# A change to a kernel

A Trainium2 kernel in Tile for eight cores. Each change is traced through the code before it is run; then its result is given, and at the end why.

## The inputs

From the reference program:

~~~python
kernel_name = 'mk_xattn_ffn_d1_seqx_r8_5b2e82'
~~~

The reference program's inputs, by name, type and shape, before any split over the cores:

~~~text
x: bfloat16 [16, 128, 128]
ctx_1024: bfloat16 [16, 128, 128]
L0_xattn_Wq: bfloat16 [128, 128]
L0_xattn_bq: bfloat16 [128]
L0_xattn_Wk: bfloat16 [128, 128]
L0_xattn_bk: bfloat16 [128]
L0_xattn_Wv: bfloat16 [128, 128]
L0_xattn_bv: bfloat16 [128]
L0_xattn_Wo: bfloat16 [128, 128]
L0_xattn_bo: bfloat16 [128]
L0_ffn_w1: bfloat16 [4, 128, 512]
L0_ffn_b1: bfloat16 [4, 512]
L0_ffn_w2: bfloat16 [4, 512, 128]
L0_ffn_b2: bfloat16 [4, 128]
L0_ffn_wr: bfloat16 [128, 4]
L0_ffn_br: bfloat16 [4]
~~~

## The kernel

This version passes the check below.

~~~python
import numpy as np
import concourse.bass as bass
import concourse.tile as tile
from concourse import mybir
from concourse.libnrt import PhysicalAddress, get_dma_mask_from_physical, logical_to_physical_core_id
BF = mybir.dt.bfloat16
F32 = mybir.dt.float32
ALU = mybir.AluOpType
ACT = mybir.ActivationFunctionType
AX = mybir.AxisListType
ET = mybir.EngineType
R8 = float(1.0 / np.sqrt(8.0))
EPS = 1e-5
def _bf16_terms(x, n):
    r = []
    for _ in range(n):
        b = np.float32(np.sqrt(max(x, 0.0)))
        b = (b.view(np.uint32) & np.uint32(0xFFFF0000)).view(np.float32)
        r.append(float(b))
        x -= float(b) ** 2
    return r
EPS3 = _bf16_terms(128 * EPS, 3)
def input_shard_spec():
    sh = (("core_a", "core_b", "hbm"), None, None)
    return {"x": sh, "ctx_1024": sh}
def _bc(ap, axis, n):
    a = ap.unsqueeze(axis)
    shape = list(a.shape)
    shape[axis] = n
    return a.broadcast_to(shape)
def kernel(tc, ins, outs):
    nc = tc.nc
    out = outs[0]
    g = lambda n: ins[n]
    with (
        tc.sbuf_pool(name="sb", bufs=1) as sb,
        tc.psum_pool(name="ps", bufs=2) as ps,
    ):
        with tc.manual_schedule(engines={ET.Activation, ET.DVE, ET.PE, ET.SP, ET.Pool}):
            o_sb = body(tc, nc, g, sb, ps)
        got = nc.dram_tensor("gathered", [8, 2, 128, 128], BF, kind="Internal")
        mark = nc.dram_tensor("mark", [1, 1], BF, kind="Internal")
        halves = [got[:, b, :, :] for b in range(2)]
        res = out[:, :, :].rearrange("(r b) s d -> b r s d", b=2)
        with tc.collective(replica_groups=[list(range(8))], shared_outs=halves, sems=2) as cc:
            for arm in tc.SwitchCoreId([ET.Pool, ET.SP]):
                rank = arm.logical % 8
                root = [logical_to_physical_core_id(arm.logical - rank + r, arm.node_id_4, trn_type="TRN2") for r in range(8)]
                to = PhysicalAddress.from_phys(root[0], node_id=arm.node_id_4)
                mask = get_dma_mask_from_physical(int(arm) % 128, root[0])
                for b in range(2):
                    cc.remote_dma(got[rank, b, :, :], o_sb[b][:], remote_sem=cc.sems[b], pid=to.pnc, routing_id=to.rid, dma_engine_mask=mask)
                if rank == 0:
                    nc.sync.dma_start(out=mark[:, :], in_=o_sb[1][0:1, 0:1])
                    for b in range(2):
                        total = sum(get_dma_mask_from_physical(p, root[0]).bit_count() for p in root)
                        cc.wait_inc(cc.sems[b], total, acquire=[halves[b]])
                        nc.sync.dma_start(out=res[b], in_=halves[b])
def body(tc, nc, g, sb, ps):
    V, S, PE, GP = nc.vector, nc.scalar, nc.tensor, nc.gpsimd
    def T(shape, name, dt=BF):
        return sb.tile(shape, dt, name=name)
    def P(tag, name, dt=F32):
        return ps.tile([128, 512 if dt == F32 else 1024], dt, name=name, tag=tag)
    def mm(o, l, r, start=False, stop=True):
        PE.matmul(o, l, r, start=start, stop=stop, skip_group_check=True)
    x_sb, c_sb = T([128, 2, 128], "x_sb"), T([128, 2, 128], "c_sb")
    wq, wk, wv, wo = (T([128, 128], n) for n in ("wq", "wk", "wv", "wo"))
    w1, w2 = T([128, 4, 512], "w1"), T([128, 4, 4, 128], "w2")
    w1r, w1c = T([128, 4, 512], "w1r"), T([128, 4, 512], "w1c")
    wr, wrr, wrd = T([128, 4], "wr"), T([128, 4], "wrr"), T([128, 4], "wrd", F32)
    wrh, wrl = T([128, 4], "wrh"), T([128, 4], "wrl")
    bqk, boc = T([128, 2], "bqk"), T([128, 1], "boc")
    bor, xb = T([128, 128], "bor"), T([128, 2, 128], "xb", F32)
    epr = T([128, 4], "epr")
    b1T = T([128, 4, 4], "b1T")
    b2p, bvp = T([128, 128], "b2p"), T([128, 128], "bvp")
    D = nc.sync.dma_start
    D(out=wq[:], in_=g("L0_xattn_Wq")[:, :])
    S.dma_start(out=c_sb[:], in_=g("ctx_1024")[:, :, :].rearrange("b s d -> s b d"))
    D(out=x_sb[:], in_=g("x")[:, :, :].rearrange("b s d -> s b d"))
    S.dma_start(out=wk[:], in_=g("L0_xattn_Wk")[:, :])
    D(out=bqk[:, 1:2], in_=g("L0_xattn_bk")[:].unsqueeze(1))
    D(out=bqk[:, 0:1], in_=g("L0_xattn_bq")[:].unsqueeze(1))
    S.preload_act_table_set("natural_log_exp_and_others")
    sh = T([128, 160], "sh")
    ident = sh[:, 15:143]
    blk = T([128, 16], "blk")
    msk = T([128, 16, 32], "msk")
    kte, kto = T([128, 2, 144], "kte"), T([128, 2, 144], "kto")
    row0 = T([128, 128], "row0")
    gb, gbp = T([128, 4, 4], "gb"), T([128, 16, 4], "gbp")
    nmk = T([128, 4, 4, 4], "nmk")
    one, cen = T([128, 4], "one"), T([128, 128], "cen")
    lg = T([128, 2, 8], "lg", F32)
    mhalf, eps, ve = T([128, 1], "mhalf", F32), T([128, 1], "eps", F32), T([128, 2], "ve", F32)
    zz = T([128, 128], "zz")
    xT2 = T([128, 2, 128], "xT2")
    V.memset(zz[:], 0.0)
    V.memset(sh[:], 0.0)
    V.memset(blk[:], 1.0)
    V.memset(msk[:], 0.0)
    V.memset(eps[:], EPS)
    V.memset(kte[:], 0.0)
    V.memset(kto[:], 0.0)
    V.memset(bvp[:], 0.0)
    V.memset(row0[:], 0.0)
    V.memset(row0[0:1, :], 1.0)
    V.memset(xT2[:], 1.0)
    GP.affine_select(out=sh[:], in_=sh[:], pattern=[[-1, 160]], compare_op=ALU.not_equal, fill=1.0, base=15, channel_multiplier=1)
    GP.affine_select(out=blk[:], in_=blk[:], pattern=[[-8, 16]], compare_op=ALU.is_ge, fill=0.0, base=0, channel_multiplier=1)
    GP.affine_select(out=blk[:], in_=blk[:], pattern=[[8, 16]], compare_op=ALU.is_ge, fill=0.0, base=7, channel_multiplier=-1)
    GP.affine_select(out=msk[:], in_=msk[:], pattern=[[-1, 16], [0, 32]], compare_op=ALU.is_ge, fill=-1.0e30, base=0, channel_multiplier=1)
    GP.memset(one[:], 1.0)
    GP.memset(nmk[:], 1.0)
    GP.affine_select(out=nmk[:], in_=nmk[:], pattern=[[1, 4], [0, 4], [-1, 4]], compare_op=ALU.not_equal, fill=0.0, base=0, channel_multiplier=0)
    GP.tensor_scalar(out=cen[:], in0=ident, scalar1=-1.0 / 128, scalar2=None, op0=ALU.add)
    blkq = T([128, 16], "blkq")
    GP.tensor_scalar(out=blkq[:], in0=blk[:], scalar1=bqk[:, 0:1], scalar2=R8, op0=ALU.mult, op1=ALU.mult)
    GP.memset(mhalf[:], -0.5)
    GP.memset(wrl[:], 0.0)
    GP.memset(lg[:], -1.0e30)
    GP.memset(b2p[:], 0.0)
    GP.memset(epr[:], 0.0)
    for i, e in enumerate(EPS3):
        GP.memset(epr[0:1, i:i + 1], e)
    D(out=wv[:], in_=g("L0_xattn_Wv")[:, :])
    w1d = g("L0_ffn_w1")[:, :, :].rearrange("e d h -> d e h")
    w1rd = g("L0_ffn_w1")[:, 127, :].unsqueeze(0).broadcast_to([128, 4, 512])
    D(out=w1[:], in_=w1d)
    D(out=bor[:], in_=g("L0_xattn_bo")[:].unsqueeze(0).broadcast_to([128, 128]))
    D(out=w1r[:, 0:2, :], in_=w1rd[:, 0:2, :])
    D(out=boc[:], in_=g("L0_xattn_bo")[:].unsqueeze(1))
    D(out=bvp[0:1, :], in_=g("L0_xattn_bv")[:].unsqueeze(0))
    D(out=w1r[:, 2:4, :], in_=w1rd[:, 2:4, :])
    D(out=wo[:], in_=g("L0_xattn_Wo")[:, :])
    with nc.allow_non_contiguous_dma("2048 biases"):
        D(out=b1T[:], in_=g("L0_ffn_b1")[:, :].rearrange("e (p j) -> p e j", j=4))
    D(out=w1c[127:128, :, :], in_=g("L0_ffn_b1")[:, :].unsqueeze(0))
    D(out=w2[:], in_=g("L0_ffn_w2")[:, :, :].rearrange("e (h j) d -> h e j d", j=4))
    D(out=wr[:], in_=g("L0_ffn_wr")[:, :])
    D(out=wrr[:], in_=g("L0_ffn_wr")[127, :].unsqueeze(0).broadcast_to([128, 4]))
    D(out=wrh[127:128, :], in_=g("L0_ffn_br")[:].unsqueeze(0))
    D(out=b2p[0:4, :], in_=g("L0_ffn_b2")[:, :])
    ws = T([128, 1], "ws", F32)
    wqc = T([128, 128], "wqc")
    V.tensor_reduce(out=ws[:], in_=wq[:], axis=AX.X, op=ALU.add)
    V.scalar_tensor_tensor(out=wqc[:], in0=ws[:].broadcast_to([128, 128]), scalar=-1.0 / 128, in1=wq[:], op0=ALU.mult, op1=ALU.add)
    cT, xT = T([128, 2, 128], "cT"), T([128, 2, 128], "xT")
    wkT, wvT, wqT = (T([128, 128], n) for n in ("wkT", "wvT", "wqT"))
    woT = T([128, 2, 128], "woT")
    st1 = T([128, 2, 6], "st1", F32)
    mv1 = T([128, 2, 2], "mv1", F32)
    ln1 = T([128, 2], "ln1", F32)
    std1, rst1 = T([128, 2], "std1", F32), T([128, 2], "rst1", F32)
    dmy = P("o", "dmy")
    def warm(n, t):
        for _ in range(n):
            mm(t[:, 384:512], zz[:], zz[:], start=True)
    warm(23, dmy)
    cT_p = P("tr", "cT_p", BF)
    for b in range(2):
        PE.transpose(cT_p[:, b * 128:(b + 1) * 128], c_sb[:, b, :], ident)
    V.tensor_copy(cT[:].rearrange("p b s -> p (b s)"), cT_p[:, 0:256])
    wq_p = P("tr", "wq_p", BF)
    PE.transpose(wq_p[:, 0:128], wqc[:], ident)
    S.copy(wqT[:], wq_p[:, 0:128])
    xT_p = P("o", "xT_p", BF)
    for b in range(2):
        PE.transpose(xT_p[:, b * 128:(b + 1) * 128], x_sb[:, b, :], ident)
    V.tensor_copy(xT[:].rearrange("p b s -> p (b s)"), xT_p[:, 0:256])
    wk_p = P("o", "wk_p", BF)
    PE.transpose(wk_p[:, 0:128], wk[:], ident)
    S.copy(wkT[:], wk_p[:, 0:128])
    for b in range(2):
        V.bn_stats(out=st1[:, b, :], in_=x_sb[:, b, :])
    q_p, k_p = [P("s", "q_p0"), P("s", "q_p1")], [P("h", "k_p0e"), P("h", "k_p0o"), P("o", "k_p1")]
    qT = T([128, 2, 128], "qT")
    warm(3, q_p[0])
    mm(q_p[0][:, 0:128], wqT[:], xT[:, 0, :], start=True)
    for i in range(2):
        mm(k_p[i][:, 0:128], wkT[:], cT[:, 0, :], start=True)
    mm(k_p[2][:, 0:128], wkT[:], cT[:, 1, :], start=True)
    mm(q_p[1][:, 0:128], wqT[:], xT[:, 1, :], start=True)
    V.tensor_scalar(out=kte[:, 0, 15:143], in0=k_p[0][:, 0:128], scalar1=bqk[:, 1:2], scalar2=None, op0=ALU.add)
    for b in range(2):
        V.bn_aggr(out=mv1[:, b, :], in_=st1[:, b, :])
    S.mul(qT[:, 0, :], q_p[0][:, 0:128], R8)
    S.activation(kto[:, 0, 14:142], k_p[1][:, 0:128], ACT.Identity, bias=bqk[:, 1:2])
    pr = [T([128, 16, 128], f"pr{b}") for b in range(2)]
    sc = [None, None]
    def qk_mul(b, r, u0, n):
        base = (kte, kto)[r][:, b, 2 * u0:2 * u0 + 128]
        src = bass.AP(tensor=base.tensor, offset=base.offset, ap=[base.ap[0], [2, n], [1, 128]])
        o = pr[b][:].rearrange("p (u r) s -> p r u s", r=2)[:, r, u0:u0 + n, :]
        V.tensor_tensor(out=o, in0=_bc(qT[:, b, :], 1, n), in1=src, op=ALU.mult)
    def qk_mm(b, r, u0, n):
        if sc[b] is None:
            sc[b] = P("s", f"sc{b}")
        for u in range(u0, u0 + n):
            w = 2 * u + r
            mm(sc[b][:, w * 16:w * 16 + 16], pr[b][:, w, :], blk[:], start=(w == 0), stop=False)
    dg = T([128, 2, 128], "dg")
    kb = T([128, 32], "kb")
    kbw = T([128, 2, 256], "kbw")
    v = T([128, 2, 128], "v")
    cbo = T([128, 1], "cbo", F32)
    def w1_sub(eng, e):
        eng.tensor_tensor(out=w1c[0:127, e, :], in0=w1[0:127, e, :], in1=w1r[0:127, e, :], op=ALU.subtract)
    def wr_sub():
        GP.tensor_tensor(out=wrd[0:127, :], in0=wr[0:127, :], in1=wrr[0:127, :], op=ALU.subtract)
        GP.tensor_copy(wrh[0:127, :], wrd[0:127, :])
        GP.tensor_tensor(out=wrl[0:127, :], in0=wrd[0:127, :], in1=wrh[0:127, :], op=ALU.subtract)
    qk_mul(0, 0, 0, 8)
    qk_mul(0, 1, 0, 4)
    kb_p = P("tr", "kb_p")
    kbw_p = P("h", "kbw_p")
    def kbw_ev(b):
        S.copy(kbw[:, b, :].rearrange("p (w h) -> p w h", h=16), kbw_p[:].rearrange("p (w b h) -> p b w h", b=2, h=16)[:, b])
    def fill(n, t):
        for _ in range(n):
            mm(t[:, 384:512], zz[:], zz[:])
    mm(kbw_p[:], ident, msk[:].rearrange("p w c -> p (w c)"), start=True, stop=False)
    S.activation(kte[:, 1, 15:143], k_p[2][:, 0:128], ACT.Identity, bias=bqk[:, 1:2])
    mm(kb_p[:, 0:16], kte[:, 0, 15:143], blkq[:], start=True, stop=False)
    mm(kb_p[:, 16:32], kte[:, 1, 15:143], blkq[:])
    S.activation(ln1[:], mv1[:, :, 1], ACT.Ln, bias=eps[:])
    S.copy(kb[:], kb_p[:, 0:32])
    S.activation(std1[:], ln1[:], ACT.Exp, scale=0.5)
    for w in range(16):
        mm(kbw_p[:, w * 32:(w + 1) * 32], sh[:, w:w + 128], kb[:], stop=(w == 15))
    S.mul(qT[:, 1, :], q_p[1][:, 0:128], R8)
    S.activation(kto[:, 1, 14:142], k_p[2][:, 0:128], ACT.Identity, bias=bqk[:, 1:2])
    V.tensor_scalar(out=dg[:, 0, :], in0=ident, scalar1=std1[:, 0:1], scalar2=None, op0=ALU.mult)
    qk_mul(0, 1, 4, 4)
    GP.tensor_tensor(out=xb[:], in0=x_sb[:], in1=_bc(bor[:], 1, 2), op=ALU.add)
    w1_sub(GP, 0)
    kbw_ev(0)
    qk_mul(1, 0, 0, 8)
    qk_mm(0, 0, 0, 8)
    S.activation(rst1[:], ln1[:], ACT.Exp, scale=-0.5)
    qk_mm(0, 1, 0, 4)
    wv_p = P("o", "wv_p", BF)
    PE.transpose(wv_p[:, 0:128], wv[:], ident)
    S.copy(wvT[:].rearrange("p (d h) -> p h d", d=8), wv_p[:, 0:128].rearrange("p (h d) -> p h d", d=8))
    qk_mm(0, 1, 4, 4)
    mm(sc[0][:, 0:256], dg[:, 0, :], kbw[:, 0, :], stop=False)
    kbw_ev(1)
    qk_mm(1, 0, 0, 8)
    nm = T([128, 2, 16], "nm")
    a = [T([128, 16, 16], f"a{b}") for b in range(2)]
    ash = [T([128, 16, 16], f"ash{b}") for b in range(2)]
    def maxes(b):
        V.tensor_reduce(out=nm[:, b, :], in_=sc[b][:, 0:256].rearrange("p (w h) -> p h w", w=16), axis=AX.X, op=ALU.max, negate=True)
        mm(sc[b][:, 0:256], ident, _bc(nm[:, b, :], 1, 16))
        S.activation(a[b][:].rearrange("p w h -> p (w h)"), sc[b][:, 0:256], ACT.Exp, scale=rst1[:, b:b + 1])
    def shifts(b):
        for h in range(2):
            ap_ = P("tr", f"ash_p{b}{h}")
            for w in range(8 * h, 8 * h + 8):
                c = (w - 8 * h) * 16
                mm(ap_[:, c:c + 16], sh[:, 30 - w:158 - w], a[b][:, w, :], start=(c == 0), stop=(c == 112))
            S.copy(ash[b][:, 8 * h:8 * h + 8, :].rearrange("p w h -> p (w h)"), ap_[:, 0:128])
    sm_p = [None]
    def sums(b):
        if sm_p[0] is None:
            sm_p[0] = P("h", "sm_p")
        for w in range(16):
            mm(sm_p[0][:, b * 16:(b + 1) * 16], ident, a[b][:, w, :], start=(w == 0), stop=(w == 15))
    maxes(0)
    v_p = P("o", "v_p")
    for b in range(2):
        mm(v_p[:, b * 128:(b + 1) * 128], row0[:], bvp[:].rearrange("o (h d) -> o d h", d=8), start=(b == 0), stop=False)
    for b in range(2):
        mm(v_p[:, b * 128:(b + 1) * 128], cT[:, b, :], wvT[:])
    mm(v_p[:, 256:257], cen[:], boc[:])
    S.copy(v[:].rearrange("p b c -> p (b c)"), v_p[:, 0:256])
    S.copy(cbo[:], v_p[:, 256:257])
    qk_mul(1, 1, 0, 8)
    V.tensor_scalar(out=dg[:, 1, :], in0=ident, scalar1=std1[:, 1:2], scalar2=None, op0=ALU.mult)
    w1_sub(V, 3)
    qk_mm(1, 1, 0, 8)
    mm(sc[1][:, 0:256], dg[:, 1, :], kbw[:, 1, :], stop=False)
    wop = T([128, 128], "wop")
    GP.tensor_copy(wop[:].rearrange("o (d h) -> o d h", d=8), wo[:].rearrange("o (h d) -> o d h", d=8))
    w1_sub(GP, 1)
    shifts(0)
    wo_p = P("o", "wo_p")
    mm(wo_p[:, 0:128], wop[:], ident, start=True)
    mm(wo_p[:, 128:256], wop[:], cen[:])
    S.copy(woT[:].rearrange("p c d -> p (c d)"), wo_p[:, 0:256])
    maxes(1)
    sums(0)
    pv = [T([128, 16, 128], f"pv{b}") for b in range(2)]
    o_p = [None, None]
    def av(b, w0, n):
        V.tensor_tensor(
            out=pv[b][:, w0:w0 + n, :].rearrange("p w (d h) -> p w d h", h=16),
            in0=_bc(v[:, b, :].rearrange("p (d h) -> p d h", h=16), 1, n),
            in1=_bc(ash[b][:, w0:w0 + n, :], 2, 8), op=ALU.mult)
    def av_mm(b, w0, n):
        if o_p[b] is None:
            o_p[b] = P("o", f"o_p{b}")
        for w in range(w0, w0 + n):
            mm(o_p[b][:, 0:128], pv[b][:, w, :], sh[:, w:w + 128], start=(w == 0), stop=(w == 15))
    sm, rc = T([128, 2, 16], "sm", F32), T([128, 2, 128], "rc")
    rT = T([128, 2, 128], "rT", F32)
    oT = T([128, 2, 128], "oT")
    x2_p, x2T_p = [None, None], [None, None]
    sq, rst2 = T([128, 131], "sq"), T([128, 2], "rst2")
    x2, x2T = T([128, 2, 128], "x2", F32), T([128, 2, 128], "x2T", F32)
    def recip_act(b):
        S.activation(sm[:, b, :], sm_p[0][:, b * 16:(b + 1) * 16], ACT.Ln)
        S.activation(rc[:, b, :].rearrange("p (d h) -> p d h", h=16), _bc(sm[:, b, :], 1, 8), ACT.Exp, scale=-1.0)
    s_gp = [None, None]
    def sums_gp(b):
        src, n = a[b], 8
        while n:
            d = T([128, n, 16], f"sum{b}{n}", F32)
            GP.tensor_tensor(out=d[:], in0=src[:, 0:n, :], in1=src[:, n:2 * n, :], op=ALU.add)
            src, n = d, n // 2
        s_gp[b] = src
    def recip(b):
        V.reciprocal(sm[:, b, :], s_gp[b][:, 0, :])
    def rc_bc(b):
        V.tensor_copy(rc[:, b, :].rearrange("p (d h) -> p d h", h=16), _bc(sm[:, b, :], 1, 8))
    def r_tr(b, ev):
        t = P("tr", f"rT_p{b}")
        mm(t[:, 0:128], rc[:, b, :], ident, start=True)
        ev(rT[:, b, :], t[:, 0:128])
    def norm(b):
        V.tensor_tensor(out=oT[:, b, :], in0=o_p[b][:, 0:128], in1=rT[:, b, :], op=ALU.mult)
    def x2c_seed(b):
        t = x2_p[b] = P("s", f"x2_p{b}")
        mm(t[:, 0:128], xT[:, b, :], cen[:], start=True, stop=False)
        mm(t[:, 0:128], boc[:].broadcast_to([128, 128]), cen[:], stop=False)
        mm(t[:, 128:131], row0[:], epr[:, 0:3], stop=False)
    def x2T_seed(b):
        t = x2T_p[b] = P("tr", f"x2T_p{b}")
        mm(t[:, 0:128], cen[:], xT[:, b, :], start=True, stop=False)
    def x2c_mm(b):
        mm(x2_p[b][:, 0:128], oT[:, b, :], woT[:, 1, :])
        mm(x2T_p[b][:, 0:128], woT[:, 1, :], oT[:, b, :])
    def ln2_stats(b):
        S.activation(sq[:], x2_p[b][:, 0:131], ACT.Square, scale=float(1.0 / np.sqrt(128.0)), accum_out=ve[:, b:b + 1])
        GP.tensor_tensor(out=rst2[:, b:b + 1], in0=ve[:, b:b + 1], in1=mhalf[:], op=ALU.pow)
    def x2T_ev(b):
        if b == 0:
            S.activation(x2T[:, b, :], x2T_p[b][:, 0:128], ACT.Identity, bias=cbo[:])
        else:
            V.tensor_scalar(out=x2T[:, b, :], in0=x2T_p[b][:, 0:128], scalar1=cbo[:], scalar2=None, op0=ALU.add)
    rb_p = [None, None]
    def x2_mm(b, tag):
        t = rb_p[b] = P(tag, f"rb_p{b}")
        mm(t[:, 128:256], oT[:, b, :], woT[:, 0, :], start=True, stop=False)
    def ln2_norm(b):
        mm(rb_p[b][:, 0:128], rst2[:, b:b + 1].broadcast_to([128, 128]), ident, stop=False)
        V.tensor_tensor(out=xT2[0:127, b, :], in0=rb_p[b][0:127, 0:128], in1=x2T[0:127, b, :], op=ALU.mult)
    def x2_add(b):
        V.tensor_tensor(out=x2[:, b, :], in0=rb_p[b][:, 128:256], in1=xb[:, b, :], op=ALU.add)
    RT = T([128, 4], "RT")
    top, hs = T([128, 2, 8], "top", F32), T([128, 2], "hs", F32)
    hm = T([128, 2, 4], "hm", F32)
    th, gt = T([128, 2, 4], "th", F32), T([128, 2, 4], "gt", F32)
    def router_mm(b, t):
        l_p = t[:, 256:260]
        mm(l_p, xT2[:, b, :], wrh[:], stop=False)
        mm(l_p, xT2[:, b, :], wrl[:])
        return l_p
    def router(b):
        V.max(out=top[:, b, :], in_=lg[:, b, :])
        V.tensor_scalar(out=hs[:, b:b + 1], in0=top[:, b, 0:1], scalar1=top[:, b, 1:2], scalar2=-0.5, op0=ALU.add, op1=ALU.mult)
        V.tensor_scalar(out=hm[:, b, :], in0=lg[:, b, 0:4], scalar1=top[:, b, 1:2], scalar2=0.5, op0=ALU.is_ge, op1=ALU.mult)
    def gates(b):
        S.activation(th[:, b, :], lg[:, b, 0:4], ACT.Tanh, bias=hs[:, b:b + 1])
    def gates_mul(b):
        V.scalar_tensor_tensor(out=gt[:, b, :], in0=th[:, b, :], scalar=1.0, in1=hm[:, b, :], op0=ALU.add, op1=ALU.mult)
    yv = {}
    hT = [[T([128, 512], f"hT{b}{e}") for e in range(4)] for b in range(2)]
    acc = T([128, 2, 128], "acc", F32)
    o_sb = [T([128, 128], f"o_sb{b}") for b in range(2)]
    w1j = w1c[:].rearrange("d e (p j) -> d e j p", j=4)
    h_ps = {}
    def gelu(b, e):
        S.activation(hT[b][e][:], h_ps[b, e][:], ACT.Gelu)
    def hw1(b, e, tag, act=True):
        h_p = h_ps[b, e] = P(tag, f"h{b}{e}")
        for j in range(4):
            mm(h_p[:, j * 128:(j + 1) * 128], w1j[:, e, j, :], xT2[:, b, :], start=(j == 0), stop=(j == 3))
        if act:
            gelu(b, e)
    def yseed(b, es, tag):
        t = P(tag, f"y_p{b}{es[0]}")
        for k, e in enumerate(es):
            yv[b, e] = t[:, k * 128:(k + 1) * 128]
            mm(yv[b, e], RT[:, e:e + 1].broadcast_to([128, 128]), ident, start=(k == 0), stop=False)
    def yw2(b, e):
        for j in range(4):
            mm(yv[b, e], hT[b][e][:, j * 128:(j + 1) * 128], w2[:, e, j, :], stop=(j == 3))
    def combine(b, e):
        V.scalar_tensor_tensor(
            out=o_sb[b][:] if e == 3 else acc[:, b, :], in0=yv[b, e], scalar=gt[:, b, e:e + 1],
            in1=x2[:, b, :] if e == 0 else acc[:, b, :], op0=ALU.mult, op1=ALU.add)
    recip_act(0)
    sums_gp(1)
    w1_sub(GP, 2)
    av(0, 0, 4)
    av(0, 4, 4)
    av(0, 8, 4)
    av(0, 12, 4)
    av_mm(0, 0, 4)
    shifts(1)
    S.preload_act_table(ACT.Gelu)
    av_mm(0, 4, 4)
    r_tr(0, V.tensor_copy)
    av(1, 0, 4)
    av_mm(0, 8, 4)
    av_mm(0, 12, 4)
    av(1, 4, 4)
    norm(0)
    recip(1)
    rc_bc(1)
    x2c_seed(0)
    x2T_seed(0)
    av_mm(1, 0, 4)
    x2c_mm(0)
    ln2_stats(0)
    S.activation(gb[:], b1T[:], ACT.Gelu)
    x2T_ev(0)
    wr_sub()
    av(1, 8, 4)
    av(1, 12, 4)
    V.tensor_tensor(out=gbp[:], in0=_bc(gb[:].rearrange("p e j -> p (e j)"), 2, 4), in1=nmk[:].rearrange("p e j f -> p (e j) f"), op=ALU.mult)
    av_mm(1, 4, 4)
    r_tr(1, S.copy)
    x2_mm(0, "h")
    x2c_seed(1)
    av_mm(1, 8, 4)
    av_mm(1, 12, 4)
    norm(1)
    ln2_norm(0)
    c_p = P("o", "c_p")
    mm(c_p[:, 0:4], b2p[:], one[:], start=True, stop=False)
    for k in range(16):
        mm(c_p[:, 0:4], w2[:, k // 4, k % 4, :], gbp[:, k, :], stop=(k == 15))
    x2T_seed(1)
    x2c_mm(1)
    x2_add(0)
    hw1(0, 0, "h", False)
    ln2_stats(1)
    gelu(0, 0)
    hw1(0, 1, "s")
    l0 = router_mm(0, x2T_p[1])
    x2_mm(1, "tr")
    V.tensor_copy(RT[:], c_p[:, 0:4])
    V.tensor_copy(lg[:, 0, 0:4], l0)
    x2T_ev(1)
    x2_add(1)
    router(0)
    hw1(0, 2, "h")
    gates(0)
    yseed(0, (0, 1), "o")
    yseed(1, (0,), "o")
    yseed(0, (2, 3), "tr")
    ln2_norm(1)
    hw1(0, 3, "s")
    yw2(0, 0)
    hw1(1, 0, "h")
    gates_mul(0)
    l1 = router_mm(1, rb_p[1])
    yw2(0, 1)
    V.tensor_copy(lg[:, 1, 0:4], l1)
    combine(0, 0)
    router(1)
    hw1(1, 1, "h")
    gates(1)
    yw2(0, 2)
    combine(0, 1)
    yw2(0, 3)
    gates_mul(1)
    hw1(1, 2, "s")
    combine(0, 2)
    yw2(1, 0)
    combine(1, 0)
    combine(0, 3)
    hw1(1, 3, "h")
    yseed(1, (1,), "tr")
    yseed(1, (2,), "s")
    yw2(1, 1)
    combine(1, 1)
    yseed(1, (3,), "h")
    yw2(1, 2)
    combine(1, 2)
    yw2(1, 3)
    combine(1, 3)
    return o_sb
~~~

## The check

Each version is built for the chip and then run in the instruction-level simulator with its race detector on. The run must end, and the outputs must be finite and agree with the reference within bounds. A version can fail by a data race, a semaphore race, a deadlock, NaN or inf, wrong values, a read of memory that it has not written, or a refusal by the build. The simulator fills memory that was never written with NaN and refuses most reads of bytes that still belong to an earlier tile. Tile gives a tile its slot at its first write; tiles of one tag take their slots in the order in which the code first writes them, while other ready work may be reordered; a deadlock over slots is found when the kernel is built.

## Change 1, to the kernel above

~~~diff
--- before.py
+++ after.py
@@ -88,7 +88,10 @@
     blk = T([128, 16], "blk")
     msk = T([128, 16, 32], "msk")
     kte, kto = T([128, 2, 144], "kte"), T([128, 2, 144], "kto")
-    row0 = T([128, 128], "row0")
+    row0p = T([128, 144], "row0p")
+    row0 = row0p[:, 15:143]
+    cTp = T([128, 2, 144], "cTp")
+    cT = cTp[:, :, 15:143]
     gb, gbp = T([128, 4, 4], "gb"), T([128, 16, 4], "gbp")
     nmk = T([128, 4, 4, 4], "nmk")
     one, cen = T([128, 4], "one"), T([128, 128], "cen")
@@ -104,8 +107,9 @@
     V.memset(kte[:], 0.0)
     V.memset(kto[:], 0.0)
     V.memset(bvp[:], 0.0)
-    V.memset(row0[:], 0.0)
-    V.memset(row0[0:1, :], 1.0)
+    V.memset(row0p[:], 0.0)
+    V.memset(row0p[0:1, 15:143], 1.0)
+    V.memset(cTp[:], 0.0)
     V.memset(xT2[:], 1.0)
     GP.affine_select(out=sh[:], in_=sh[:], pattern=[[-1, 160]], compare_op=ALU.not_equal, fill=1.0, base=15, channel_multiplier=1)
     GP.affine_select(out=blk[:], in_=blk[:], pattern=[[-8, 16]], compare_op=ALU.is_ge, fill=0.0, base=0, channel_multiplier=1)
@@ -137,16 +141,16 @@
     with nc.allow_non_contiguous_dma("2048 biases"):
         D(out=b1T[:], in_=g("L0_ffn_b1")[:, :].rearrange("e (p j) -> p e j", j=4))
     D(out=w1c[127:128, :, :], in_=g("L0_ffn_b1")[:, :].unsqueeze(0))
-    D(out=w2[:], in_=g("L0_ffn_w2")[:, :, :].rearrange("e (h j) d -> h e j d", j=4))
     D(out=wr[:], in_=g("L0_ffn_wr")[:, :])
     D(out=wrr[:], in_=g("L0_ffn_wr")[127, :].unsqueeze(0).broadcast_to([128, 4]))
     D(out=wrh[127:128, :], in_=g("L0_ffn_br")[:].unsqueeze(0))
+    D(out=w2[:], in_=g("L0_ffn_w2")[:, :, :].rearrange("e (h j) d -> h e j d", j=4))
     D(out=b2p[0:4, :], in_=g("L0_ffn_b2")[:, :])
     ws = T([128, 1], "ws", F32)
     wqc = T([128, 128], "wqc")
     V.tensor_reduce(out=ws[:], in_=wq[:], axis=AX.X, op=ALU.add)
     V.scalar_tensor_tensor(out=wqc[:], in0=ws[:].broadcast_to([128, 128]), scalar=-1.0 / 128, in1=wq[:], op0=ALU.mult, op1=ALU.add)
-    cT, xT = T([128, 2, 128], "cT"), T([128, 2, 128], "xT")
+    xT = T([128, 2, 128], "xT")
     wkT, wvT, wqT = (T([128, 128], n) for n in ("wkT", "wvT", "wqT"))
     woT = T([128, 2, 128], "woT")
     st1 = T([128, 2, 6], "st1", F32)
@@ -161,7 +165,7 @@
     cT_p = P("tr", "cT_p", BF)
     for b in range(2):
         PE.transpose(cT_p[:, b * 128:(b + 1) * 128], c_sb[:, b, :], ident)
-    V.tensor_copy(cT[:].rearrange("p b s -> p (b s)"), cT_p[:, 0:256])
+    V.tensor_copy(cT, cT_p[:, 0:256].rearrange("p (b s) -> p b s", b=2))
     wq_p = P("tr", "wq_p", BF)
     PE.transpose(wq_p[:, 0:128], wqc[:], ident)
     S.copy(wqT[:], wq_p[:, 0:128])
@@ -179,8 +183,8 @@
     warm(3, q_p[0])
     mm(q_p[0][:, 0:128], wqT[:], xT[:, 0, :], start=True)
     for i in range(2):
-        mm(k_p[i][:, 0:128], wkT[:], cT[:, 0, :], start=True)
-    mm(k_p[2][:, 0:128], wkT[:], cT[:, 1, :], start=True)
+        mm(k_p[i][:, 0:128], wkT[:], cTp[:, 0, 15:143], start=True)
+    mm(k_p[2][:, 0:128], wkT[:], cTp[:, 1, 15:143], start=True)
     mm(q_p[1][:, 0:128], wqT[:], xT[:, 1, :], start=True)
     V.tensor_scalar(out=kte[:, 0, 15:143], in0=k_p[0][:, 0:128], scalar1=bqk[:, 1:2], scalar2=None, op0=ALU.add)
     for b in range(2):
@@ -217,6 +221,19 @@
     kbw_p = P("h", "kbw_p")
     def kbw_ev(b):
         S.copy(kbw[:, b, :].rearrange("p (w h) -> p w h", h=16), kbw_p[:].rearrange("p (w b h) -> p b w h", b=2, h=16)[:, b])
+    vs = [T([128, 4, 128], f"vs{b}") for b in range(2)]
+    vs_p = [None, None]
+    bv_dh = bvp[:].rearrange("o (h d) -> o d h", d=8)
+    def vs_bias(b, tag, w0, w1_):
+        if vs_p[b] is None:
+            vs_p[b] = P(tag, f"vs_p{b}")
+        for w in range(w0, w1_):
+            mm(vs_p[b][:, w * 128:(w + 1) * 128], row0p[:, w:w + 128], bv_dh, start=(w == 0), stop=False)
+    def vs_mm(b):
+        for w in range(4):
+            mm(vs_p[b][:, w * 128:(w + 1) * 128], cTp[:, b, w:w + 128], wvT[:])
+    def vs_ev(b):
+        S.copy(vs[b][:].rearrange("p w c -> p (w c)"), vs_p[b][:])
     def fill(n, t):
         for _ in range(n):
             mm(t[:, 384:512], zz[:], zz[:])
@@ -244,8 +261,13 @@
     PE.transpose(wv_p[:, 0:128], wv[:], ident)
     S.copy(wvT[:].rearrange("p (d h) -> p h d", d=8), wv_p[:, 0:128].rearrange("p (h d) -> p h d", d=8))
     qk_mm(0, 1, 4, 4)
+    vs_bias(0, "tr", 0, 3)
     mm(sc[0][:, 0:256], dg[:, 0, :], kbw[:, 0, :], stop=False)
     kbw_ev(1)
+    vs_bias(0, "tr", 3, 4)
+    vs_bias(1, "h", 0, 3)
+    vs_mm(0)
+    vs_ev(0)
     qk_mm(1, 0, 0, 8)
     nm = T([128, 2, 16], "nm")
     a = [T([128, 16, 16], f"a{b}") for b in range(2)]
@@ -254,13 +276,12 @@
         V.tensor_reduce(out=nm[:, b, :], in_=sc[b][:, 0:256].rearrange("p (w h) -> p h w", w=16), axis=AX.X, op=ALU.max, negate=True)
         mm(sc[b][:, 0:256], ident, _bc(nm[:, b, :], 1, 16))
         S.activation(a[b][:].rearrange("p w h -> p (w h)"), sc[b][:, 0:256], ACT.Exp, scale=rst1[:, b:b + 1])
-    def shifts(b):
-        for h in range(2):
-            ap_ = P("tr", f"ash_p{b}{h}")
-            for w in range(8 * h, 8 * h + 8):
-                c = (w - 8 * h) * 16
-                mm(ap_[:, c:c + 16], sh[:, 30 - w:158 - w], a[b][:, w, :], start=(c == 0), stop=(c == 112))
-            S.copy(ash[b][:, 8 * h:8 * h + 8, :].rearrange("p w h -> p (w h)"), ap_[:, 0:128])
+    def shifts(b, w0, n):
+        ap_ = P("tr", f"ash_p{b}{w0}")
+        for k in range(n):
+            w = w0 + k
+            mm(ap_[:, k * 16:k * 16 + 16], sh[:, 30 - w:158 - w], a[b][:, w, :], start=(k == 0), stop=(k == n - 1))
+        S.copy(ash[b][:, w0:w0 + n, :].rearrange("p w h -> p (w h)"), ap_[:, 0:n * 16])
     sm_p = [None]
     def sums(b):
         if sm_p[0] is None:
@@ -268,41 +289,46 @@
         for w in range(16):
             mm(sm_p[0][:, b * 16:(b + 1) * 16], ident, a[b][:, w, :], start=(w == 0), stop=(w == 15))
     maxes(0)
+    pv = [T([128, 16, 128], f"pv{b}") for b in range(2)]
+    o_p = [None, None]
+    def av(b, w0, n):
+        V.tensor_tensor(
+            out=pv[b][:, w0:w0 + n, :].rearrange("p w (d h) -> p w d h", h=16),
+            in0=_bc(v[:, b, :].rearrange("p (d h) -> p d h", h=16), 1, n) if w0 else vs[b][:, 0:n, :].rearrange("p w (d h) -> p w d h", h=16),
+            in1=_bc((ash if w0 else a)[b][:, w0:w0 + n, :], 2, 8), op=ALU.mult)
+    def av_mm(b, w0, n):
+        if o_p[b] is None:
+            o_p[b] = P("o", f"o_p{b}")
+        for w in range(w0, w0 + n):
+            mm(o_p[b][:, 0:128], pv[b][:, w, :], sh[:, w:w + 128] if w0 else ident, start=(w == 0), stop=(w == 15))
     v_p = P("o", "v_p")
     for b in range(2):
-        mm(v_p[:, b * 128:(b + 1) * 128], row0[:], bvp[:].rearrange("o (h d) -> o d h", d=8), start=(b == 0), stop=False)
+        mm(v_p[:, b * 128:(b + 1) * 128], row0, bv_dh, start=(b == 0), stop=False)
     for b in range(2):
-        mm(v_p[:, b * 128:(b + 1) * 128], cT[:, b, :], wvT[:])
+        mm(v_p[:, b * 128:(b + 1) * 128], cTp[:, b, 15:143], wvT[:])
     mm(v_p[:, 256:257], cen[:], boc[:])
-    S.copy(v[:].rearrange("p b c -> p (b c)"), v_p[:, 0:256])
-    S.copy(cbo[:], v_p[:, 256:257])
+    vs_bias(1, "h", 3, 4)
+    vs_mm(1)
+    S.copy(v[:, 0, :], v_p[:, 0:128])
+    vs_ev(1)
     qk_mul(1, 1, 0, 8)
     V.tensor_scalar(out=dg[:, 1, :], in0=ident, scalar1=std1[:, 1:2], scalar2=None, op0=ALU.mult)
-    w1_sub(V, 3)
+    av(0, 0, 4)
     qk_mm(1, 1, 0, 8)
     mm(sc[1][:, 0:256], dg[:, 1, :], kbw[:, 1, :], stop=False)
     wop = T([128, 128], "wop")
     GP.tensor_copy(wop[:].rearrange("o (d h) -> o d h", d=8), wo[:].rearrange("o (h d) -> o d h", d=8))
     w1_sub(GP, 1)
-    shifts(0)
+    shifts(0, 4, 4)
+    shifts(0, 8, 8)
     wo_p = P("o", "wo_p")
+    av_mm(0, 0, 4)
+    maxes(1)
     mm(wo_p[:, 0:128], wop[:], ident, start=True)
     mm(wo_p[:, 128:256], wop[:], cen[:])
-    S.copy(woT[:].rearrange("p c d -> p (c d)"), wo_p[:, 0:256])
-    maxes(1)
     sums(0)
-    pv = [T([128, 16, 128], f"pv{b}") for b in range(2)]
-    o_p = [None, None]
-    def av(b, w0, n):
-        V.tensor_tensor(
-            out=pv[b][:, w0:w0 + n, :].rearrange("p w (d h) -> p w d h", h=16),
-            in0=_bc(v[:, b, :].rearrange("p (d h) -> p d h", h=16), 1, n),
-            in1=_bc(ash[b][:, w0:w0 + n, :], 2, 8), op=ALU.mult)
-    def av_mm(b, w0, n):
-        if o_p[b] is None:
-            o_p[b] = P("o", f"o_p{b}")
-        for w in range(w0, w0 + n):
-            mm(o_p[b][:, 0:128], pv[b][:, w, :], sh[:, w:w + 128], start=(w == 0), stop=(w == 15))
+    S.copy(v[:, 1, :], v_p[:, 128:256])
+    S.copy(cbo[:], v_p[:, 256:257])
     sm, rc = T([128, 2, 16], "sm", F32), T([128, 2, 128], "rc")
     rT = T([128, 2, 128], "rT", F32)
     oT = T([128, 2, 128], "oT")
@@ -334,7 +360,7 @@
         t = x2_p[b] = P("s", f"x2_p{b}")
         mm(t[:, 0:128], xT[:, b, :], cen[:], start=True, stop=False)
         mm(t[:, 0:128], boc[:].broadcast_to([128, 128]), cen[:], stop=False)
-        mm(t[:, 128:131], row0[:], epr[:, 0:3], stop=False)
+        mm(t[:, 128:131], row0, epr[:, 0:3], stop=False)
     def x2T_seed(b):
         t = x2T_p[b] = P("tr", f"x2T_p{b}")
         mm(t[:, 0:128], cen[:], xT[:, b, :], start=True, stop=False)
@@ -342,7 +368,10 @@
         mm(x2_p[b][:, 0:128], oT[:, b, :], woT[:, 1, :])
         mm(x2T_p[b][:, 0:128], woT[:, 1, :], oT[:, b, :])
     def ln2_stats(b):
-        S.activation(sq[:], x2_p[b][:, 0:131], ACT.Square, scale=float(1.0 / np.sqrt(128.0)), accum_out=ve[:, b:b + 1])
+        if b == 0:
+            V.tensor_tensor_reduce(out=sq[:], in0=x2_p[b][:, 0:131], in1=x2_p[b][:, 0:131], scale=1.0 / 128, scalar=0.0, op0=ALU.mult, op1=ALU.add, accum_out=ve[:, b:b + 1])
+        else:
+            S.activation(sq[:], x2_p[b][:, 0:131], ACT.Square, scale=float(1.0 / np.sqrt(128.0)), accum_out=ve[:, b:b + 1])
         GP.tensor_tensor(out=rst2[:, b:b + 1], in0=ve[:, b:b + 1], in1=mhalf[:], op=ALU.pow)
     def x2T_ev(b):
         if b == 0:
@@ -403,23 +432,24 @@
             in1=x2[:, b, :] if e == 0 else acc[:, b, :], op0=ALU.mult, op1=ALU.add)
     recip_act(0)
     sums_gp(1)
-    w1_sub(GP, 2)
-    av(0, 0, 4)
+    wr_sub()
     av(0, 4, 4)
     av(0, 8, 4)
     av(0, 12, 4)
-    av_mm(0, 0, 4)
-    shifts(1)
+    av(1, 0, 4)
+    av_mm(0, 4, 4)
+    shifts(1, 4, 4)
+    shifts(1, 8, 8)
+    S.copy(woT[:].rearrange("p c d -> p (c d)"), wo_p[:, 0:256])
+    av_mm(0, 8, 4)
+    r_tr(0, S.copy)
     S.preload_act_table(ACT.Gelu)
-    av_mm(0, 4, 4)
-    r_tr(0, V.tensor_copy)
-    av(1, 0, 4)
-    av_mm(0, 8, 4)
     av_mm(0, 12, 4)
     av(1, 4, 4)
+    av(1, 8, 4)
     norm(0)
     recip(1)
-    rc_bc(1)
+    av(1, 12, 4)
     x2c_seed(0)
     x2T_seed(0)
     av_mm(1, 0, 4)
@@ -427,22 +457,22 @@
     ln2_stats(0)
     S.activation(gb[:], b1T[:], ACT.Gelu)
     x2T_ev(0)
-    wr_sub()
-    av(1, 8, 4)
-    av(1, 12, 4)
+    rc_bc(1)
     V.tensor_tensor(out=gbp[:], in0=_bc(gb[:].rearrange("p e j -> p (e j)"), 2, 4), in1=nmk[:].rearrange("p e j f -> p (e j) f"), op=ALU.mult)
     av_mm(1, 4, 4)
+    av_mm(1, 8, 4)
+    av_mm(1, 12, 4)
     r_tr(1, S.copy)
     x2_mm(0, "h")
     x2c_seed(1)
-    av_mm(1, 8, 4)
-    av_mm(1, 12, 4)
-    norm(1)
-    ln2_norm(0)
     c_p = P("o", "c_p")
     mm(c_p[:, 0:4], b2p[:], one[:], start=True, stop=False)
     for k in range(16):
         mm(c_p[:, 0:4], w2[:, k // 4, k % 4, :], gbp[:, k, :], stop=(k == 15))
+    norm(1)
+    ln2_norm(0)
+    w1_sub(GP, 2)
+    w1_sub(V, 3)
     x2T_seed(1)
     x2c_mm(1)
     x2_add(0)
~~~

### Trace

1. The hunks, in order.
 - `row0` becomes columns 15:143 of a padded `row0p` [128,144], and `cT` becomes a view of a padded `cTp` [128,2,144]. Both pads are zeroed on VectorE.
 - The `w2` DMA moves behind `wr`, `wrr` and `wrh`.
 - The `cT` evacuation becomes a 3-D copy, and the K matmuls read `cTp[:, b, 15:143]`.
 - New `vs`, `vs_p` (tags "tr" and "h"), `vs_bias`, `vs_mm` and `vs_ev`.
 - `shifts` takes a window range. `av` and `av_mm` use `vs`, `a` and `ident` for windows 0 to 3.
 - The `v_p` copies are split and partly delayed. `av_mm(0, 0, 4)` moves ahead of the `wo_p` matmuls.
 - `ln2_stats(0)` moves from ScalarE to `V.tensor_tensor_reduce`.
 - In the tail, `wr_sub`, `w1_sub`, `rc_bc`, the `woT` copy, `c_p` and `norm(1)` are reordered.

2. Padded operands. `V.memset(row0p[:], 0.0)` and `V.memset(cTp[:], 0.0)` write all 144 columns. The largest window read is `w:w + 128` with w=3, columns 3 to 130. Nothing unwritten is read, and the later `tensor_copy(cT, ...)` matches shape [128,2,128].

3. Is the shifted V right? Column w+s of `cTp` holds context row s+w-15.
 - w=0: rows s<15 read zero and s=15 reads row 0. w=3: s=12 reads row 0.
 - The old path placed the product through `sh[:, w:w+128]`, which is one where p=w+m-15, so it picked the same row.
 - `row0p[:, w:w+128]` is one from s=15-w on, so the bias reaches only valid rows.
 - With the shift already in `vs`, the unshifted `a` and `ident` are the matching pair. The values agree.

4. Accumulation in `vs_p`. Four blocks of 128 fp32 fill one 2 KiB bank exactly. Only w=0 has `start`; the blocks w=1,2,3 find clear bits and overwrite, then `vs_mm` adds. The Trainium skill's PSUM page gives this as a sound idiom for disjoint columns. The `sc[0]` matmul issued between lies in another bank, so the bits of `vs_p` survive.

5. Tag "tr", by first write: cT_p, wq_p, kb_p, vs_p0, ash_p04, ash_p08, ash_p14, ash_p18, rT_p0, x2T_p0, rT_p1, x2T_p1, rb_p1, y_p02, y_p11.
 - vs_p0 needs wq_p, read by the `wqT` copy.
 - ash_p08 needs vs_p0, read by `vs_ev(0)`.
 - x2T_p1 needs x2T_p0, read by `x2T_ev(0)`.
 - Each of these reads is written earlier in the code.

6. Tag "h", up to h00: k_p0e, k_p0o, kbw_p, vs_p1, sm_p, rb_p0, h00. vs_p1 waits for the `kto[:, 0]` activation, sm_p for `kbw_ev(1)`, rb_p0 for `vs_ev(1)`, h00 for `recip_act(0)`. All precede.

7. Tag "o": does delaying the `v_p` copies close a cycle?
 - `wo_p = P("o", "wo_p")` is called first, but `av_mm(0, 0, 4)` writes first, so o_p0 takes the slot of wv_p, already copied to `wvT`.
 - wo_p then needs the slot of v_p, whose last reads are `S.copy(v[:, 1, :], ...)` and `S.copy(cbo[:], ...)`, written after the wo_p matmuls.
 - On ScalarE these copies stand behind the `shifts(0, ...)` copies and the Exp of `maxes(1)`. That Exp needs the `maxes(1)` matmul, which stands on TensorE before `mm(wo_p...)`.
 - VectorE's reduce for `maxes(1)` stands behind `av(0, 0, 4)`, which needs `vs[0]` and `a[0]`, both earlier.
 - So TensorE pauses at wo_p, ScalarE runs on, and v_p is freed: no cycle.
 - o_p1 and c_p then use the slots freed by `norm(0)` and the `woT` copy. c_p may precede `norm(1)`, since o_p1 holds only one slot.

8. Moved reads.
 - `v[:, 1]` and `cbo` are written before `av(1, 4, 4)` and `x2T_ev(0)`; `woT` before `x2c_mm(0)`.
 - `rc_bc(1)` follows `recip(1)` and precedes `r_tr(1, S.copy)`.
 - `wr_sub` follows its DMAs and precedes `router_mm`.
 - `w1_sub(GP, 2)` and `w1_sub(V, 3)` precede `hw1(0, 2)` and `hw1(0, 3)`.
 - Every reader still finds its writer ahead of it.

9. `ln2_stats(0)`: `V.tensor_tensor_reduce(out=sq[:], in0=x2_p[b][:, 0:131], in1=x2_p[b][:, 0:131], ...)`. `x2_p[b]` comes from `P("s", ...)`, so both tensor inputs lie in PSUM.
 - The arithmetic would be right: the squares sum at scale 1/128, and columns 128:131 carry eps through `epr`.
 - Is the operand pair legal? The Trainium skill's PSUM page says that a VectorE instruction may take at most one tensor input from PSUM, and that a second one is read as zeros without an error from the chip. Its exceptions are pointer scalars and two match pairs; this instruction is neither.
 - That both inputs name the same bytes does not help, as they are still two tensor inputs.
 - The older code keeps the rule: `norm` multiplies `o_p` by `rT`, moved to SBUF, and `ln2_norm` multiplies `rb_p` by `x2T`, also in SBUF.

10. What follows from step 9? A check of operand rules refuses the instruction at build. If none exists and the machine rule is followed in the run, the products are all zero, `ve[:, 0]` is 0, and `pow` with -0.5 in `rst2` gives inf. If the simulator simply reads both, the values are right. The printed lines do not show which applies.

11. Weighing. The slots, windows and reordered reads close. The one standing fault is the pair of PSUM tensor inputs in `ln2_stats(0)`, which is on every path. A build-time refusal is met first and is the likeliest form, with inf from a zeroed second operand next. The forecast is a refusal by the build, with some chance that nothing enforces the rule.

Verdict before the run: the build refuses it (chance of passing: 27 in 100).

### Result

The version was refused by the build.

~~~text
AssertionError: custom_op TENSOR_TENSOR_REDUCE: in0 and in1 are both PSUM; copy one to SBUF first
~~~

## Trying a fix

Step 9 already found this. The build's `TENSOR_TENSOR_REDUCE` with in0 and in1 both PSUM is the `ln2_stats(0)` call, whose two inputs are `x2_p[b][:, 0:131]`. The repair copies that block to SBUF in fp32 on VectorE and passes it as `in1`, so the statistics still leave ScalarE.

~~~diff
--- before.py
+++ after.py
@@ -335,4 +335,5 @@
     x2_p, x2T_p = [None, None], [None, None]
     sq, rst2 = T([128, 131], "sq"), T([128, 2], "rst2")
+    x2s = T([128, 131], "x2s", F32)
     x2, x2T = T([128, 2, 128], "x2", F32), T([128, 2, 128], "x2T", F32)
     def recip_act(b):
@@ -370,5 +371,6 @@
     def ln2_stats(b):
         if b == 0:
-            V.tensor_tensor_reduce(out=sq[:], in0=x2_p[b][:, 0:131], in1=x2_p[b][:, 0:131], scale=1.0 / 128, scalar=0.0, op0=ALU.mult, op1=ALU.add, accum_out=ve[:, b:b + 1])
+            V.tensor_copy(x2s[:], x2_p[b][:, 0:131])
+            V.tensor_tensor_reduce(out=sq[:], in0=x2_p[b][:, 0:131], in1=x2s[:], scale=1.0 / 128, scalar=0.0, op0=ALU.mult, op1=ALU.add, accum_out=ve[:, b:b + 1])
         else:
             S.activation(sq[:], x2_p[b][:, 0:131], ACT.Square, scale=float(1.0 / np.sqrt(128.0)), accum_out=ve[:, b:b + 1])
~~~

One PSUM input is left, and the fp32 copy keeps the squares and the three eps columns exact, so `ve[:, 0]` is the same sum. `x2s` adds 524 bytes per partition, and both reads of `x2_p0` precede `h01`, which reuses its slot. The refusal may have hidden a further fault: another rule of the custom op, its bf16 `out`, or a slot cycle in the reordered tail. The trace of slots closes, so a pass is likelier. Chance of passing: 77 in 100.

The patched version passed the check.

The run confirms that one PSUM and one SBUF input are accepted and that the values stay within bounds; the patched version was not run on a chip. The patch cures the fault for the check and keeps the statistics on VectorE. It gives up the direct read: VectorE gains a copy before the reduce, in a queue that also holds `rc_bc(1)` and `norm(1)`, plus the tile `x2s`. No other place needs mending.

## Why change 1 failed

The deciding rule is in the build's message and in the Trainium skill's PSUM page: a VectorE instruction takes at most one tensor input from PSUM, and naming the same bytes twice makes no exception. Before the change these lines were safe because the same sum was a ScalarE `ACT.Square` with `accum_out`, which has one tensor input.

On a chip. The build refuses this version, so no program exists and nothing reaches a chip.

The trace in hindsight. The forecast was right, and by the real cause: step 9 decided it.

One count in step 2 is false: "The largest window read is `w:w + 128` with w=3, columns 3 to 130". The K and V matmuls read `cTp[:, b, 15:143]`, and the bias matmul reads `row0`, so the highest column read is 142. The 144-column memsets still cover it.

Step 10 left open whether anything enforces the rule; the message settles that the builder does. The slot orders of steps 5 to 7, recounted with `bufs=2`, hold. The patched version keeps those lines, so the check accepts the `vs_p` accumulation, the delayed `v_p` copies and the moved reads.

To carry over. When a VectorE instruction takes two tensor inputs, as when a ScalarE square-and-sum is moved there, check in which memory each of them lies. At most one may lie in PSUM, and the same PSUM tile given twice is two PSUM inputs. A pointer scalar does not count.
